# A change to a kernel

A Trainium2 kernel in raw Bass. Each change is traced through the code before it is run; then its result is given, and at the end why.

## The inputs

The reference program's inputs, by name, type and shape:

~~~text
L0_attn_x: float32 [1, 2048, 256]
L0_attn_w_qkv: float32 [768, 256]
L0_attn_w_out: float32 [256, 256]
L0_ffn_rg_w: float32 [16, 256]
L0_ffn_ru_w: float32 [16, 256]
L0_ffn_extra_scale: float32 [16]
L0_ffn_extra_bias: float32 [16]
L0_ffn_Wg: float32 [16, 176, 256]
L0_ffn_Wu: float32 [16, 176, 256]
L0_ffn_Wd: float32 [16, 256, 176]
L0_ffn_Sg: float32 [352, 256]
L0_ffn_Su: float32 [352, 256]
L0_ffn_Sd: float32 [256, 352]
L0_c: float32 [1, 256]
L0_wmod: float32 [256, 1536]
~~~

## The kernel

This version passes the check below. Parts that the changes do not touch are left out, as marked.

~~~python
from contextlib import ExitStack
import concourse.bass as bass
from concourse import mybir
P = 128
S_LEN, D = 2048, 256
HEADS, DH = 16, 16
CH = 64
KD = D // P
TILES = S_LEN // P
GROUPS = TILES // 2
NE, TOPK, FI = 16, 4, 176
FH = FI // 2
SH_I = 2 * FI
# ... lines 14 to 16 left out
ROWS = 3 * DH
VALID = 2 * ROWS
MASKS = 2 * (CH - 1)
WIN = 3 * CH
CAP = S_LEN + P
STEPS = (S_LEN * TOPK + NE * (P - 1)) // P
ONE_V = 2 * DH
# ... lines 24 to 30 stand in the diff
U32 = mybir.dt.uint32
I32 = mybir.dt.int32
ALU = mybir.AluOpType
ACT = mybir.ActivationFunctionType
AX = mybir.AxisListType
def plain(eng):
    eng.nop(nofuse=True)
# ... lines 38 to 54 left out
def runs(n, low, high=None):
    return not isinstance(n, int) or (n >= low and (high is None or n <= high))
class Chain:
    def __init__(self, eng, sem, base):
        self.eng, self.sem, self.base, self.k = eng, sem, base, 0
    def mark(self, ins):
        ins.then_inc(self.sem, 1)
        self.k += 1
        return self
    def wait(self, is_plain=False):
        self.eng.wait_ge(self.sem, self.base + self.k)
        if is_plain:
            plain(self.eng)
def attention_and_routing(nc, A, T, ctx, own):
# ... lines 69 to 72 left out
    def sem(name):
        return own.enter_context(nc.semaphore(name))
    def sems(name, n):
        return [sem(f"{name}{i}") for i in range(n)]
    ident, iota_e, pack = T["ident"], T["iota_e"], T["pack"]
# ... lines 78 to 128 left out
    pk = sb("pk", [P, 2, 2, 3 * TOPK])
    onehot = sb("onehot", [P, 2, 2, TOPK, NE])
    ohw = sb("ohw", [P, 2, TOPK, NE])
    ohs = sb("ohs", [P, 2, TOPK, NE])
# ... lines 133 to 135 left out
    slot_u = sb("slot_u", [P, 2, 2, TOPK], U32)
    X, Y = pb("X", [P, 512]), pb("Y", [P, 512])
# ... lines 138 to 140 left out
    c_ld, wm_ld, w_ld, k_ld, e_ld = sem("c_ld"), sems("wm_ld", 2), sem("w_ld"), sem("k_ld"), sem("e_ld")
    c_exp, c_dve, c_col_done = sem("c_exp"), sem("c_dve"), sem("c_col_done")
    mod_mm, mod_cp, gate_dve = sem("mod_mm"), sem("mod_cp"), sem("gate_dve")
    w_hi, w_lo, wo_dve, wo_hi, cst = sem("w_hi"), sem("w_lo"), sem("wo_dve"), sem("wo_hi"), sem("cst")
    pre_pool, kv_st = sem("pre_pool"), sem("kv_st")
    xin_ld, xres_ld = sems("xin_ld", 2), sems("xres_ld", 4)
    ln1_dve, ln1_act, ln1_mod, h1_ready = [sem(x) for x in ("ln1_dve", "ln1_act", "ln1_mod", "h1_ready")]
    th1_mm, hT_hi, hT_lo, carry = sem("th1_mm"), sem("hT_hi"), sem("hT_lo"), sem("carry")
    qk_mm, qk_hi, qk_lo, qk_st, qk_ld = [sem(x) for x in ("qk_mm", "qk_hi", "qk_lo", "qk_st", "qk_ld")]
    v_mm, v_ev = sem("v_mm"), sem("v_ev")
    s_mm, s_red, mt_mm, mt_cp = sem("s_mm"), sem("s_red"), sem("mt_mm"), sem("mt_cp")
    mm_ld = sems("mm_ld", 2)
    st_mm, exp_done, pv_mm, nrm = sem("st_mm"), sem("exp_done"), sem("pv_mm"), sem("nrm")
    to_mm, oT_hi, oT_lo, out_mm = sem("to_mm"), sem("oT_hi"), sem("oT_lo"), sem("out_mm")
    ln2_dve, ln2_act, ln2_mod, h2_ready = [sem(x) for x in ("ln2_dve", "ln2_act", "ln2_mod", "h2_ready")]
    th2_mm, h2T_hi, h2T_lo = sem("th2_mm"), sem("h2T_hi"), sem("h2T_lo")
    x1_st, h2_st, disp = sems("x1_st", 4), sems("h2_st", 4), sems("disp", 4)
    r_mm, r_act, r_dve, rank_mm, p_dve = [sem(x) for x in ("r_mm", "r_act", "r_dve", "rank_mm", "p_dve")]
    z_set = sem("z_set")
    cnt_mm, cnt_cp = sem("cnt_mm"), sem("cnt_cp")
# ... lines 161 to 163 left out
    x_t = A["x"].rearrange("(c n q) d -> n c q d", c=2, n=TILES)
# ... lines 165 to 171 left out
    def _(eng):
        eng.dma_start(c_in[:, :], A["c"]).then_inc(c_ld, 16)
        def load_in(tiles, par):
            for j, n in enumerate(tiles):
                for c in range(2):
                    src = x_t[n, c] if not isinstance(n, int) or n >= 0 else (A["x"][0:CH, :], x_t[TILES - 1, 0])[c]
# ... lines 178 to 180 left out
        eng.dma_start(wmod[:, :, 0:2 * D], A["wmod"][:, :, 0:2 * D]).then_inc(wm_ld[0], 16)
        eng.dma_start(ident[:, :], A["ident"]).then_inc(k_ld, 16)
        eng.dma_start(tri_raw[:, :, :], A["tris"]).then_inc(k_ld, 16)
        eng.dma_start(mk_raw[:, :, :], A["masks"]).then_inc(k_ld, 16)
        eng.dma_start(iota_e[:, :, :], A["iotas"]).then_inc(k_ld, 16)
# ... lines 186 to 188 left out
        for g in range(GROUPS):
            eng.dma_start(T["kv_scr"][g], kval[:, 0 if g == 0 else 1, :].bitcast(F32)).then_inc(kv_st, 16)
        eng.wait_ge(kv_st, 16 * GROUPS)
# ... lines 192 to 246 left out
        for t in range(4):
            eng.wait_ge(x1_st[t], 16 * (TILES // 4) + 16)
            eng.wait_ge(h2_st[t], 16 * (TILES // 4) + 16)
            eng.wait_ge(disp[t], 16 * TOPK * (TILES // 4) + 16)
    @block.scalar
    def _(eng):
        for j, w in enumerate(("wq", "wk", "wv", "wo")):
            eng.dma_start(w_raw[:, :, j * D:(j + 1) * D], A[w]).then_inc(w_ld, 16)
        eng.dma_start(wmod[:, :, 2 * D:6 * D], A["wmod"][:, :, 2 * D:6 * D]).then_inc(wm_ld[1], 16)
        eng.dma_start(r_raw[:, :, 0:NE], A["rg"]).then_inc(e_ld, 16)
        eng.dma_start(r_raw[:, :, NE:2 * NE], A["ru"]).then_inc(e_ld, 16)
        eng.dma_start(esc[:, 0, :], A["escale"].partition_broadcast(P)).then_inc(e_ld, 16)
        eng.dma_start(esc[:, 1, :], A["ebias"].partition_broadcast(P)).then_inc(e_ld, 16)
# ... lines 260 to 268 left out
        def hT_hi_part(g, par, bank, tiles):
# ... lines 270 to 273 left out
            for j in tiles:
                eng.activation(hT[:, par, :, 0, :, CH * (1 + j):CH * (2 + j)], v[:, j], ACT.Copy).then_inc(hT_hi, 1)
        def qk_hi_part(g):
            if not isinstance(g, int) or g >= 1:
                eng.wait_ge(qk_st, 32 * g)
            for j, (ev, bank) in enumerate(((q_ev, X), (q_ev, Y), (k_ev, X), (k_ev, Y))):
                eng.wait_ge(qk_mm, 4 * g + j + 1)
                w = ev.shape[3]
                eng.activation(ev[:, 0, j % 2, :], bank[:, 0:w], ACT.Copy).then_inc(qk_hi, 1)
        def v_out(n, t, bank):
# ... lines 284 to 286 left out
            eng.activation(VW[:, t, :, 0:2 * DH].rearrange("p h (w d) -> p w h d", w=2),
                           bank[:, :].rearrange("p (w h d) -> p w h d", w=2, h=HEADS), ACT.Copy).then_inc(v_ev, 1)
        def max_out(n, e, p2, bank):
# ... lines 290 to 292 left out
            eng.activation(mT[:, p2, :], bank[0:HEADS, 0:P], ACT.Copy).then_inc(mt_cp, 1)
# ... lines 294 to 296 left out
        eng.activation(w_hl[:, :, 0, 0:3 * D], w_raw[:, :, 0:3 * D], ACT.Copy).then_inc(w_hi, 1)
# ... lines 298 to 304 left out
        eng.activation(w_hl[:, :, 0, 3 * D:4 * D], w_raw[:, :, 3 * D:4 * D], ACT.Copy).then_inc(wo_hi, 1)
        max_out(0, 0, 0, X)
        def tile(n, t, e, i):
            m, tm = n - 1, (t - 1) % 4
            if runs(n, 1):
                eng.wait_ge(to_mm, m + 1)
                eng.activation(oT[:, 0, :, :], X[:, 0:D].rearrange("p (k x) -> p k x", k=KD), ACT.Copy).then_inc(oT_hi, 1)
# ... lines 312 to 337 left out
        def h2T_hi_part(m, tm, bank):
            eng.wait_ge(th2_mm, m + 1)
            eng.activation(h2T[:, tm, 0, :, :], bank[:, 0:D].rearrange("p (k x) -> p k x", k=KD), ACT.Copy).then_inc(h2T_hi, 1)
# ... lines 341 to 353 left out
        eng.activation(oT[:, 0, :, :], Y[:, 0:D].rearrange("p (k x) -> p k x", k=KD), ACT.Copy).then_inc(oT_hi, 1)
# ... lines 355 to 362 left out
    def _(eng):
        for t in range(4):
            for credit in (x1_st[t], h2_st[t]):
                eng.nop(nofuse=True).then_inc(credit, 16)
# ... lines 367 to 380 left out
        def ln1_modulate(g):
# ... lines 382 to 384 left out
            eng.tensor_tensor(h1t[:, :, :], xn1[:, :, :], mod[:, 1:2, :].broadcast_to([P, 2, D]), ALU.mult).then_inc(ln1_mod, 1)
# ... lines 386 to 388 left out
            eng.tensor_tensor(h1[:, :, :], h1t[:, :, :], mod[:, 0:1, :].broadcast_to([P, 2, D]), ALU.add).then_inc(h1_ready, 1)
# ... lines 390 to 397 left out
        def ln2_modulate(m, tm, im):
# ... lines 399 to 401 left out
            eng.tensor_tensor(h2t[:, :], xn2[:, :], mod[:, 3, :], ALU.mult).then_inc(ln2_mod, 1)
            eng.wait_ge(ln2_mod, m + 1)
            if runs(m, 4):
                eng.wait_ge(th2_mm, m)
                eng.wait_ge(h2_st[tm], 16 * im + 16)
                eng.wait_ge(disp[tm], 16 * TOPK * im + 16)
            eng.tensor_tensor(h2[:, tm, :], h2t[:, :], mod[:, 2, :], ALU.add).then_inc(h2_ready, 1)
# ... lines 409 to 435 left out
    def _(eng):
# ... lines 437 to 441 left out
        ch.mark(eng.tensor_scalar(c_tmp[:, 1, :], c_tmp[:, 0, :], 1.0, None, ALU.add)).wait()
        ch.mark(eng.reciprocal(c_tmp[:, 2, :], c_tmp[:, 1, :])).wait()
        ch.mark(eng.tensor_tensor(c_tmp[:, 3, :], c_in[:, :], c_tmp[:, 2, :], ALU.mult)).wait()
        for k in range(KD):
            eng.tensor_scalar(c_col[:, k, :], ones_f[:, :], c_tmp[:, 3, k:k + 1], None, ALU.mult).then_inc(c_col_done, 1)
        def rstd(ch, which, w):
            v, y, a, b = [ln_nw[:, which, i, 0:w] for i in range(4)]
            ch.mark(eng.tensor_scalar(v, ln_mv[:, which, 0:w, 1], EPS, None, ALU.add)).wait()
            ch.mark(eng.tensor_scalar(y.bitcast(I32), v.bitcast(I32), -0.5, float(0x5F3759DF), ALU.mult, ALU.add)).wait()
            for i in range(3):
                ch.mark(eng.scalar_tensor_tensor(out=a, in0=y, scalar=-0.5, in1=y, op0=ALU.mult, op1=ALU.mult)).wait()
                ch.mark(eng.tensor_tensor(b, a, v, ALU.mult)).wait()
                to = ln_rs[:, which, 0:w] if i == 2 else y
                ch.mark(eng.scalar_tensor_tensor(out=to, in0=b, scalar=1.5, in1=y, op0=ALU.add, op1=ALU.mult)).wait()
# ... lines 456 to 492 left out
        eng.tensor_scalar(mod[:, 0, :], SB[0][:, 0:D], 1.0, None, ALU.mult).then_inc(mod_cp, 1)
        eng.tensor_scalar(mod[:, 1, :], SB[0][:, D:2 * D], 1.0, None, ALU.add).then_inc(mod_cp, 1)
        eng.wait_ge(w_hi, 1)
        eng.tensor_tensor(w_hl[:, :, 1, 0:3 * D], w_raw[:, :, 0:3 * D], f(w_hl[:, :, 0, 0:3 * D]), ALU.subtract).then_inc(w_lo, 1)
# ... lines 497 to 500 left out
        for i in range(2):
            eng.tensor_copy(MM[i][0:MASKS, :].rearrange("p (h x) -> p h x", h=HEADS),
                            mk_raw[0:MASKS, 1:2, :].broadcast_to([MASKS, HEADS, P])).then_inc(cst, 1)
# ... lines 504 to 508 left out
        eng.tensor_tensor(r_hl[:, :, 1, :], r_raw[:, :, :], f(r_hl[:, :, 0, :]), ALU.subtract).then_inc(cst, 1)
# ... lines 510 to 514 left out
        eng.tensor_scalar(mod[:, 2, :], SB[1][:, D:2 * D], 1.0, None, ALU.mult).then_inc(mod_cp, 1)
        eng.tensor_scalar(mod[:, 3, :], TB[0][:, 0:D], 1.0, None, ALU.add).then_inc(mod_cp, 1)
        for i, raw in enumerate((SB[1][:, 0:D], TB[0][:, D:2 * D])):
# ... lines 518 to 521 left out
            ch.mark(eng.tensor_scalar(g_tmp[:, 1, :], raw, 0.0, 2.0, ALU.is_ge, ALU.mult)).wait()
            ch.mark(eng.tensor_tensor(g_tmp[:, 0, :], raw, g_tmp[:, 2, :], ALU.max)).wait()
            eng.scalar_tensor_tensor(out=(gates[:, 0, :], T["gb"][:, :])[i], in0=g_tmp[:, 1, :], scalar=-1.0,
                                     in1=g_tmp[:, 0, :], op0=ALU.add, op1=ALU.mult).then_inc(gate_dve, 2)
        eng.wait_ge(gate_dve, 5)
        for k in range(KD):
            eng.tensor_tensor(w_raw[:, k, 3 * D:4 * D], w_raw[:, k, 3 * D:4 * D], gates[:, 0, :], ALU.mult).then_inc(wo_dve, 1)
        eng.wait_ge(wo_hi, 1)
        eng.tensor_tensor(w_hl[:, :, 1, 3 * D:4 * D], w_raw[:, :, 3 * D:4 * D], f(w_hl[:, :, 0, 3 * D:4 * D]),
                          ALU.subtract).then_inc(w_lo, 1)
        for q in range(4):
            row_max(0, 0, q)
        def normalise(m):
# ... lines 535 to 540 left out
            for c in range(2):
                r = slice(c * CH, (c + 1) * CH)
                eng.tensor_tensor(o_n[r, :].rearrange("p (b h d) -> p b h d", b=2, h=8), v[r, :, :, c * DH:(c + 1) * DH],
                                  rden[r, :, :].unsqueeze(3).broadcast_to([CH, 2, 8, DH]), ALU.mult).then_inc(nrm, 1)
        def oT_lo_part(m, bank):
            eng.wait_ge(oT_hi, m + 1)
            eng.tensor_tensor(oT[:, 1, :, :], bank[:, 0:D].rearrange("p (k x) -> p k x", k=KD), f(oT[:, 0, :, :]),
                              ALU.subtract).then_inc(oT_lo, 1)
# ... lines 549 to 563 left out
        def h2T_lo_part(m, tm, bank):
            eng.wait_ge(h2T_hi, m + 1)
            eng.tensor_tensor(h2T[:, tm, 1, :, :], bank[:, 0:D].rearrange("p (k x) -> p k x", k=KD),
                              f(h2T[:, tm, 0, :, :]), ALU.subtract).then_inc(h2T_lo, 1)
        def b3(ap):
            return ap.unsqueeze(2).broadcast_to([P, 2, NE])
        def route_scores(g, bank):
# ... lines 571 to 573 left out
            c.mark(eng.tensor_scalar(rt[:, 1, :, :], rt[:, 0, :, :], 1.0, None, ALU.add)).wait()
            c.mark(eng.reciprocal(rt[:, 2, :, :], rt[:, 1, :, :])).wait()
            c.mark(eng.tensor_tensor(rt[:, 3, :, :], v[:, :, 0, :], rt[:, 2, :, :], ALU.mult)).wait()
            c.mark(eng.tensor_tensor(rt[:, 4, :, :], v[:, :, 1, :], rt[:, 3, :, :], ALU.mult)).wait()
            c.mark(eng.scalar_tensor_tensor(out=rt[:, 9, :, :], in0=rt[:, 4, :, :], scalar=-1.0, in1=rt[:, 4, :, :],
                                            op0=ALU.mult, op1=ALU.max)).wait()
            c.mark(eng.tensor_reduce(r_sm[:, 0, :], rt[:, 9, :, :], AX.X, ALU.max, negate=True)).wait()
            c.mark(eng.tensor_tensor(rt[:, 5, :, :], rt[:, 9, :, :], b3(r_sm[:, 0, :]), ALU.add))
            assert c.k == 7
        def route(g, par):
            c = Chain(eng, r_dve, R_OPS * g + 7)
            eng.wait_ge(r_act, 2 * g + 2)
            c.mark(eng.tensor_reduce(r_sm[:, 1, :], rt[:, 6, :, :], AX.X, ALU.add)).wait()
            c.mark(eng.reciprocal(r_sm[:, 2, :], r_sm[:, 1, :])).wait()
            c.mark(eng.tensor_tensor(rt[:, 7, :, :], rt[:, 6, :, :], b3(r_sm[:, 2, :]), ALU.mult)).wait()
# ... lines 589 to 596 left out
            c.mark(eng.tensor_scalar(pk[:, par, :, 0:TOPK], top8i[:, :, 0:TOPK], 1.0, None, ALU.mult)).wait()
            c.mark(eng.tensor_tensor(onehot[:, par], pk[:, par, :, 0:TOPK].unsqueeze(3).broadcast_to([P, 2, TOPK, NE]),
                                     iota_e[:, 0:1, :].unsqueeze(1).broadcast_to([P, 2, TOPK, NE]), ALU.is_equal))
            c.mark(eng.tensor_tensor(rt[:, 3, :, :], rt[:, 7, :, :], esc[:, 0:1, :].broadcast_to([P, 2, NE]), ALU.mult)).wait()
            c.mark(eng.tensor_scalar(rt[:, 4, :, :], rt[:, 3, :, :], 1.0, None, ALU.add)).wait()
            c.mark(eng.tensor_tensor(ohw[:, :, :, :], onehot[:, par], rt[:, 4, :, :].unsqueeze(2).broadcast_to([P, 2, TOPK, NE]),
                                     ALU.mult)).wait()
# ... lines 604 to 606 left out
            with nc.allow_low_precision(reason="zeros and ones"):
                c.mark(eng.tensor_reduce(mask_e[:, par], onehot[:, par].rearrange("p a k x -> p a x k"), AX.X, ALU.add)).wait()
            c.mark(eng.tensor_tensor(msum[:, par, 1, :], f(msum[:, par, 0, :]), f(mask_e[:, par, 0, :]), ALU.add)).wait()
            c.mark(eng.tensor_tensor(msum[:, 1 - par, 0, :], f(msum[:, par, 1, :]), f(mask_e[:, par, 1, :]), ALU.add))
            assert c.k == R_OPS - 7
        def place(g, n, par, bank, prev=None):
# ... lines 613 to 615 left out
            c.mark(eng.tensor_tensor(rank_f[:, :, :], v, iota_e[:, 1:2, :].broadcast_to([P, 2, NE]), ALU.add)).wait()
            c.mark(eng.tensor_tensor(ohs[:, :, :, :], onehot[:, par], rank_f[:, :, :].unsqueeze(2).broadcast_to([P, 2, TOPK, NE]),
                                     ALU.mult)).wait()
            c.mark(eng.tensor_reduce(pk[:, par, :, TOPK:2 * TOPK], ohs[:, :, :, :], AX.X, ALU.add)).wait()
# ... lines 620 to 623 left out
            c.mark(eng.tensor_scalar(pack[:, bass.ds(n, 2), :], pk[:, par], 1.0, None, ALU.mult)).wait()
# ... lines 625 to 661 left out
    def _(eng):
# ... lines 663 to 675 left out
        def project_qk(g, par, own_bank=True):
            eng.wait_ge(hT_lo, 2 * g + 3)
            eng.wait_ge(carry, g + 1)
            for j, bank in enumerate((X, Y, X, Y)):
                if j >= 2:
                    eng.wait_ge(qk_lo, 4 * g + j - 1)
                col = (j // 2) * D + (j % 2) * P
# ... lines 683 to 687 left out
        def project_v(n, j, par, bank):
            for c in range(2):
                win = slice(CH * j, CH * (j + 2))
# ... lines 691 to 694 left out
        def scores(n, j, par, q):
# ... lines 696 to 698 left out
            eng.matmul(bank[:, :].rearrange("p (h x) -> p h x", h=4), mask_qry[:, :],
                       mask_key[0:MASKS, :].unsqueeze(1).broadcast_to([MASKS, 4, P]), start=True, stop=True)
# ... lines 701 to 776 left out
        def tile(n, t, e, i):
# ... lines 778 to 786 left out
            if j == 0 and runs(n, 0, TILES - 3):
                eng.wait_ge(mt_cp, n + 1)
                if isinstance(n, int) and n == 0:
# ... lines 790 to 860 left out
        ranks(GROUPS - 2, 0, Y)
        eng.wait_ge(ln2_dve, L2_OPS * m + 1)
        transpose_h2(m, 3, X)
        eng.wait_ge(p_dve, P_OPS * (GROUPS - 2) + 1)
        router(GROUPS - 1, 2, Y)
        ranks(GROUPS - 1, 1, X)
        eng.wait_ge(r_dve, R_OPS * (GROUPS - 1) + 4)
        eng.matmul(Y[:, 0:NE], tri[:, 1, :], msum[:, 0, 0, :], start=True, stop=True).then_inc(cnt_mm, 1)
def experts_and_output(nc, A, T, out, ctx, own):
# ... lines 870 to 873 left out
    def sem(name):
        return own.enter_context(nc.semaphore(name))
    def sems(name, n):
        return [sem(f"{name}{i}") for i in range(n)]
    ident, iota_e, pack, count, gb = T["ident"], T["iota_e"], T["pack"], T["count"], T["gb"]
    xs, ys = T["xs_scr"], T["ys_scr"]
    NS = STEPS_RUN
    gu_raw = sb("gu_raw", [P, NE, KD, 2 * FI])
    dn_raw = sb("dn_raw", [FH, NE, 2, D])
    gu_hl = sb("gu_hl", [P, RING, KD, 2, 2 * FI], F32R)
    dn_hl = sb("dn_hl", [FH, RING, 2, 2, D], F32R)
    sgu_raw = sb("sgu_raw", [P, KD, 2, SH_I])
    sdn_raw = sb("sdn_raw", [FH, 4, D])
    sgu_hl = sb("sgu_hl", [P, KD, 2, 2, SH_I], F32R)
    sdn_hl = sb("sdn_hl", [FH, 4, 2, D], F32R)
    steps_c = sb("steps_c", [P, 1 + 2 * NE])
    tab = sb("tab", [P, 8, NE])
    tab2 = sb("tab2", [P, 2, NE, NE])
    col = sb("col", [P, 8])
    pad_i = sb("pad_i", [P, 2, NE], I32)
    step_i = sb("step_i", [1, 3, P], I32)
    g_oh = sb("g_oh", [P, TILES, TOPK, NE])
    g_sh = sb("g_sh", [P, TILES, TOPK])
    g_row = sb("g_row", [P, TILES, TOPK])
    g_idx = sb("g_idx", [P, TILES, TOPK], U32)
# ... lines 899 to 902 left out
    aT = sb("aT", [FH, 2, 2, 4, P], F32R)
# ... lines 904 to 906 left out
    y_in = sb("y_in", [P, 2, TOPK, D])
    o_st = sb("o_st", [P, 2, D])
    w_now = sb("w_now", [P, 2, TOPK])
    idx_now = sb("idx_now", [P, 2, TOPK], U32)
    XT = [pb(f"XT{i}", [P, 512]) for i in range(2)]
    GU = [pb(f"GU{i}", [P, 512]) for i in range(2)]
    HT = [pb(f"HT{i}", [P, 512]) for i in range(2)]
# ... lines 914 to 920 stand in the diff
    ht_mm, aT_hi, aT_lo = sem("ht_mm"), sem("aT_hi"), sem("aT_lo")
    y_mm, y_out = sem("y_mm"), sem("y_out")
    ys_st = sems("ys_st", 4)
    x1_ld, y_gt, fin_dve, o_out = sems("x1_ld", 2), sems("y_gt", 2), sem("fin_dve"), sems("o_out", 2)
    w_cp, idx_cp = sem("w_cp"), sem("idx_cp")
    block = ctx.enter_context(nc.Block())
    def three(eng, dst, pairs):
        for i, (l_hi, l_lo, r_hi, r_lo) in enumerate(pairs):
            for j, (a, b) in enumerate(((l_hi, r_hi), (l_lo, r_hi), (l_hi, r_lo))):
                mm = eng.matmul(dst, a, b, start=(i + j == 0), stop=(i == len(pairs) - 1 and j == 2))
        return mm
    ITEMS = NS + TILES
# ... lines 933 to 938 stand in the diff
                row = eng.value_load(pad_i[0:1, 0, bass.ds(4 * i + e, 1)], min_val=0, max_val=NE * CAP)
                eng.dma_start(xs[bass.ds(row, P), :], T["zeros"][:, :]).then_inc(pad_st, 16)
        eng.wait_ge(step_tab, 1)
        eng.wait_ge(pad_st, 16 * NE)
        def load_x(w, t):
            if runs(w, 4):
                eng.wait_ge(xt_mm, w - 3)
            row = eng.value_load(step_i[0:1, 0, bass.ds(w, 1)], min_val=0, max_val=NE * CAP)
            eng.dma_start(x_st[:, t, :], xs[bass.ds(row, P), :]).then_inc(xs_ld[t], 16)
        def store_y(w, t):
            eng.wait_ge(y_out, w + 1)
            plain(eng)
            eng.dma_start(ys[bass.ds(P * w, P), :], y_st[:, t, :]).then_inc(ys_st[t], 16)
        for t in range(4):
            load_x(t, t)
        def step(w, t, i):
            if runs(w, 2):
                store_y(w - 2, (t - 2) % 4)
            if runs(w, 0, NS - 5):
                load_x(w + 4, t)
            else:
                load_h2(w + 4 - NS, t)
        def load_h2(n, t):
            eng.wait_ge(xt_mm, NS + n - 3)
            plain(eng)
            eng.dma_start(x_st[:, t, :], T["h2_scr"][n]).then_inc(xs_ld[t], 16)
        for_steps(eng, step, NS)
        store_y(NS - 2, 2)
        store_y(NS - 1, 3)
# ... lines 968 to 982 left out
            if runs(n, 0, TILES - 5):
                load_h2(n + 4, t)
            if runs(n, 1):
                store_out(n - 1, (t - 1) % 4)
        for_tiles(eng, tile)
        store_out(TILES - 1, 3)
# ... lines 989 to 1005 stand in the diff
                eng.wait_ge(gu_mm, w - 1)
            eng.activation(xT[:, p2, 0, :, :], XT[p2][:, 0:D].rearrange("p (k x) -> p k x", k=KD), ACT.Copy).then_inc(xT_hi2, 1)
# ... lines 1008 to 1035 stand in the diff
            eng.tensor_tensor(gu_hl[:, r, :, 1, :], raw_g, gu_hl[:, r, :, 0, :].bitcast(F32), ALU.subtract).then_inc(w_split, 1)
            eng.tensor_tensor(dn_hl[:, r, :, 1, :], raw_d, dn_hl[:, r, :, 0, :].bitcast(F32), ALU.subtract).then_inc(w_split, 1)
# ... lines 1038 to 1050 stand in the diff
        with eng.Fori(1, NE // RING) as i:
            for r in range(RING):
                e = RING * i + r
                last = eng.value_load(pad_i[0:1, 1, bass.ds(e - RING, 1)], min_val=0, max_val=NS)
                eng.wait_ge(y_mm, last)
# ... lines 1056 to 1064 stand in the diff
                plain(eng)
            eng.tensor_copy(idx_now[:, t % 2, :], g_idx[:, bass.ds(n, 1), :].rearrange("p o k -> p (o k)")).then_inc(idx_cp, 1)
            eng.wait_ge(idx_cp, n + 1)
            plain(eng)
            for k in range(TOPK):
                eng.indirect_dma_start(y_in[:, t % 2, k, :], None, ys,
                                       bass.IndirectOffsetOnAxis(ap=idx_now[:, t % 2, k:k + 1], axis=0)).then_inc(y_gt[t % 2], 16)
        for_tiles(eng, tile)
    @block.vector
    def _(eng):
        c = Chain(eng, tb, 0)
        def row(i):
            return tab[:, i, :]
        n_t, cum, before, shift, pads = row(0), row(1), row(2), row(3), row(4)
        eng.wait_ge(cst_ld, 16)
        j128, ringw, part = steps_c[:, 1:1 + NE], steps_c[:, 1 + NE:1 + 2 * NE], steps_c[:, 0:1]
        e_row, e_cap = iota_e[:, 0, :], iota_e[:, 1, :]
        def over(ap, outer):
            return (ap.unsqueeze(2) if outer else ap.unsqueeze(1)).broadcast_to([P, NE, NE])
        c.mark(eng.tensor_tensor(tab2[:, 0], over(count[:, :], True), over(j128, False), ALU.is_gt)).wait()
        c.mark(eng.tensor_reduce(n_t, tab2[:, 0], AX.X, ALU.add))
        c.mark(eng.tensor_tensor(tab2[:, 1], over(e_row, False), over(e_row, True), ALU.is_le)).wait()
        c.mark(eng.tensor_tensor(tab2[:, 0], tab2[:, 1], over(n_t, False), ALU.mult)).wait()
        c.mark(eng.tensor_reduce(cum, tab2[:, 0], AX.X, ALU.add)).wait()
        c.mark(eng.tensor_tensor(before, cum, n_t, ALU.subtract))
        c.mark(eng.tensor_tensor(pads, e_cap, count[:, :], ALU.add)).wait()
        c.mark(eng.tensor_copy(pad_i[:, 0, :], pads))
        c.mark(eng.tensor_scalar(pad_i[:, 1, :], cum, 1.0, None, ALU.max))
        assert c.k == TB_PAD
        c.mark(eng.scalar_tensor_tensor(out=shift, in0=before, scalar=-float(P), in1=e_cap, op0=ALU.mult, op1=ALU.add))
        c.mark(eng.tensor_scalar(row(5), cum, part, None, ALU.is_le)).wait()
        c.mark(eng.tensor_reduce(col[:, 0:1], row(5), AX.X, ALU.add))
        c.mark(eng.tensor_tensor(row(6), row(5), ringw, ALU.mult)).wait()
        c.mark(eng.tensor_reduce(col[:, 2:3], row(6), AX.X, ALU.add))
        c.mark(eng.tensor_scalar(row(7), e_row, col[:, 0:1], None, ALU.is_equal)).wait()
        c.mark(eng.tensor_tensor(row(6), row(7), shift, ALU.mult)).wait()
        c.mark(eng.tensor_reduce(col[:, 4:5], row(6), AX.X, ALU.add)).wait()
        c.mark(eng.scalar_tensor_tensor(out=col[:, 5:6], in0=part, scalar=float(P), in1=col[:, 4:5], op0=ALU.mult, op1=ALU.add))
# ... lines 1103 to 1119 stand in the diff
                              xT[:, p2, 0, :, :].bitcast(F32), ALU.subtract).then_inc(xT_lo2, 1)
        def a_lo(w, p2, k):
            eng.wait_ge(aT_hi, w + 1)
            eng.tensor_tensor(aT[:, p2, 1, 0:k, :], HT[p2][0:FH, 0:k * P].rearrange("p (k x) -> p k x", k=k),
                              aT[:, p2, 0, 0:k, :].bitcast(F32), ALU.subtract).then_inc(aT_lo, 1)
# ... lines 1125 to 1155 stand in the diff
            eng.wait_ge(y_mm, NS + n + 1)
            eng.wait_ge(x1_ld[p2], 16 * i2 + 16)
            c.mark(eng.tensor_tensor(z_in[:, p2, :], YP[p2][:, 0:D], x1_in[:, p2, :], ALU.add)).wait()
            eng.wait_ge(y_gt[p2], 16 * TOPK * (i2 + 1))
            acc = z_in[:, p2, :]
            for k in range(TOPK):
                if k == TOPK - 1 and runs(n, 2):
                    eng.wait_ge(o_out[p2], 32 * i2)
                to = o_st[:, p2, :] if k == TOPK - 1 else z_in[:, p2, :]
                c.mark(eng.scalar_tensor_tensor(out=to, in0=y_in[:, p2, k, :], scalar=w_now[:, p2, k:k + 1],
                                                in1=acc, op0=ALU.mult, op1=ALU.add))
                if k < TOPK - 1:
                    c.wait()
            assert c.k == FIN
# ... lines 1170 to 1194 stand in the diff
        for a in range(3):
            mm = eng.matmul(YP[0][0:1, a * P:(a + 1) * P], col[:, a + 1:a + 2], ident[:, :], start=True, stop=True)
        mm.then_inc(col_mm, 1)
        eng.wait_ge(step_tab, 1)
        def transpose_x(w, t, count):
            eng.wait_ge(xs_ld[t], 16 * count)
            if runs(w, 2):
                eng.wait_ge(xT_lo2, w - 1)
            for k in range(KD):
                mm = eng.transpose(XT[t % 2][:, k * P:(k + 1) * P], x_st[:, t, k * P:(k + 1) * P], ident[:, :])
            mm.then_inc(xt_mm, 1)
        def x_pairs(p2, k):
# ... lines 1207 to 1213 stand in the diff
            three(eng, GU[p2][:, 0:2 * FI],
                  [x_pairs(p2, k) + tuple(gu_hl[:, bass.ds(slot, 1), k, hl, :].rearrange("p o x -> p (o x)") for hl in range(2))
                   for k in range(KD)]).then_inc(gu_mm, 1)
        def transpose_a(w, t, tiles):
            p2 = t % 2
            eng.wait_ge(gated, w + 1)
            if runs(w, 2):
                eng.wait_ge(aT_lo, w - 1)
            for k in range(tiles):
                mm = eng.transpose(HT[p2][0:FH, k * P:(k + 1) * P], h_act[:, p2, k * FH:(k + 1) * FH], ident[:, :])
            mm.then_inc(ht_mm, 1)
        def down(w, t, slot):
            p2 = t % 2
            eng.wait_ge(aT_lo, w + 1)
            if runs(w, 2):
                eng.wait_ge(y_out, w - 1)
            three(eng, YP[p2][:, 0:D],
                  [(aT[:, p2, 0, k, :], aT[:, p2, 1, k, :]) +
                   tuple(dn_hl[:, bass.ds(slot, 1), k, hl, :].rearrange("p o x -> p (o x)") for hl in range(2))
                   for k in range(2)]).then_inc(y_mm, 1)
# ... lines 1234 to 1249 stand in the diff
            eng.wait_ge(aT_lo, w + 1)
            if runs(n, 2):
                eng.wait_ge(fin_dve, FIN * (n - 2) + 1)
            else:
                eng.wait_ge(y_out, w - 1)
            three(eng, YP[p2][:, 0:D], [(aT[:, p2, 0, k, :], aT[:, p2, 1, k, :], sdn_hl[:, k, 0, :], sdn_hl[:, k, 1, :])
                                        for k in range(4)]).then_inc(y_mm, 1)
        def tile(n, t, e, i):
            w, p2 = NS + n, t % 2
            eng.wait_ge(xT_lo2, w + 1)
            eng.wait_ge(gated, w)
# ... lines 1261 to 1272 stand in the diff
        T = {}
        for name, shape in (("q_scr", (GROUPS, 2, 2, P, 2 * P)), ("k_scr", (GROUPS, 2, 2, P, 2 * WIN)),
                            ("kv_scr", (GROUPS, HEADS, WIN)), ("x1_scr", (TILES, P, D)), ("h2_scr", (TILES, P, D)),
                            ("xs_scr", (NE * CAP + P, D)), ("ys_scr", (STEPS_RUN * P, D))):
            T[name] = nc.dram_tensor(name, shape, F32).ap()
        for name, shape in (("ident", [P, P]), ("iota_e", [P, 2, NE]), ("gb", [P, D]), ("pack", [P, TILES, 3 * TOPK]),
                            ("count", [P, NE]), ("zeros", [P, D])):
            T[name] = keep.enter_context(nc.sbuf_tensor(name, shape, F32))
        with ExitStack() as ctx:
            attention_and_routing(nc, A, T, ctx, keep)
        with ExitStack() as ctx:
            experts_and_output(nc, A, T, out, ctx, keep)
def constants():
# ... lines 1286 to 1297 left out
    iotas = np.broadcast_to(np.stack([e, e * CAP]), (P, 2, NE))
    ring = np.where(np.arange(NE) % RING == RING - 1, 1 - RING, 1)
# ... lines 1300 to 1302 left out
def host_layout(x):
# ... lines 1304 to 1309 left out
    a = {"x": g["x"][0], "c": np.ascontiguousarray(g["c"].reshape(KD, P).T),
# ... lines 1311 to 1313 left out
         "egu": np.ascontiguousarray(np.concatenate([g["Wg"], g["Wu"]], 1).reshape(NE, 2 * FI, KD, P).transpose(3, 0, 2, 1)),
         "ed": np.ascontiguousarray(g["Wd"].reshape(NE, D, 2, FH).transpose(3, 0, 2, 1)),
         "sgu": np.ascontiguousarray(np.stack([g["Sg"], g["Su"]]).reshape(2, SH_I, KD, P).transpose(3, 2, 0, 1)),
         "sd": cols(g["Sd"], FH)}
    return a | constants()
def kernel(**inputs):
# ... lines 1320 to 1324 left out
    A = {name[3:]: nc.dram_tensor(name, a.shape, mybir.dt.from_np(a.dtype), kind="ExternalInput").ap()
         for name, a in arrays.items()}
    out = nc.dram_tensor("out_x", (S_LEN, D), F32, kind="ExternalOutput").ap()
    program(nc, A, out)
    result = run_bass_kernel_spmd(nc, [arrays], core_ids=[0])
    return np.asarray(result.results[0]["out_x"]).reshape(1, S_LEN, D)
~~~

## The check

Each version is built for the chip and then run in the instruction-level simulator with its race detector on. The run must end, and the outputs must be finite and agree with the reference within bounds. A version can fail by a data race, a semaphore race, a deadlock, NaN or inf, wrong values, a read of memory that it has not written, or a refusal by the build. The simulator fills memory that was never written with NaN and refuses most reads of bytes that still belong to an earlier tile. The race detector takes semaphore waits and drains, with what follows from them, as order. Queue order serves between TensorE's matmuls and transposes, except in the row-tile case below; on another engine it does not order a compute instruction's write after an earlier compute instruction's read, whatever the distance. It also counts as data races, when nothing orders them, two engines on one PSUM bank and 32-partition quadrant, reads included; two matmuls from different row tiles of one tiling mode into one bank and quadrant; and two Pool instructions in which different Q7 cores both read or both write the same 16 partitions, the cores being counted from each operand's start partition. A wait on an engine's compute instruction covers its earlier compute instructions. Most reads of SBUF or PSUM bytes last written under another tensor's name are refused, padding included.

## Change 1, to the kernel above

~~~diff
--- before.py
+++ after.py
@@ -24,7 +24,7 @@
 VC = ONE_V + 1
 STEPS_RUN = -(-STEPS // 4) * 4
 RING = 4
-TB_PAD, TB_COL = 9, 22
+TB_PAD, TB_COL = 9, 23
 SH_OPS, FIN = 5, 1 + TOPK
 F32 = mybir.dt.float32
 F32R = mybir.dt.float32r
@@ -914,7 +914,8 @@
     YP = [pb(f"YP{i}", [P, 512]) for i in range(2)]
     cst_ld, sh_ld, wq_ld = sem("cst_ld"), sem("sh_ld"), sems("wq_ld", 4)
     tb, col_mm, step_tab, g_tab = sem("tb"), sem("col_mm"), sem("step_tab"), sem("g_tab")
-    pad_st, w_split, sh_split = sem("pad_st"), sem("w_split"), sem("sh_split")
+    pad_st, sh_split = sem("pad_st"), sem("sh_split")
+    first_hi, first_lo, w_split = sem("first_hi"), sem("first_lo"), sem("w_split")
     xs_ld = sems("xs_ld", 4)
     xt_mm, xT_hi2, xT_lo2 = sem("xt_mm"), sem("xT_hi2"), sem("xT_lo2")
     gu_mm, silu, gated = sem("gu_mm"), sem("silu"), sem("gated")
@@ -933,6 +934,8 @@
     @block.sync
     def _(eng):
         eng.dma_start(steps_c[:, :], A["steps"]).then_inc(cst_ld, 16)
+        for t in range(4):
+            eng.nop(nofuse=True).then_inc(ys_st[t], 16)
         eng.wait_ge(tb, TB_PAD)
         with eng.Fori(0, NE // 4) as i:
             for e in range(4):
@@ -989,17 +992,12 @@
         for t in range(2):
             eng.wait_ge(o_out[t], 32 * (TILES // 2))
         for t in range(4):
-            eng.wait_ge(ys_st[t], 16 * (NS // 4))
+            eng.wait_ge(ys_st[t], 16 * (NS // 4) + 16)
         eng.wait_ge(pad_st, 16 * NE)
     @block.scalar
     def _(eng):
-        for q in range(4):
-            e = slice(4 * q, 4 * q + 4)
-            eng.dma_start(gu_raw[:, e], A["egu"][:, e]).then_inc(wq_ld[q], 16)
-            eng.dma_start(dn_raw[:, e], A["ed"][:, e]).then_inc(wq_ld[q], 16)
-            if q == 1:
-                eng.dma_start(sgu_raw[:, :, :, :], A["sgu"]).then_inc(sh_ld, 16)
-                eng.dma_start(sdn_raw[:, :, :], A["sd"]).then_inc(sh_ld, 16)
+        eng.dma_start(gu_raw[:, 0:RING], A["egu"][:, 0:RING]).then_inc(wq_ld[0], 16)
+        eng.dma_start(dn_raw[:, 0:RING], A["ed"][:, 0:RING]).then_inc(wq_ld[0], 16)
         def x_hi(w, p2):
             eng.wait_ge(xt_mm, w + 1)
             if runs(w, 2):
@@ -1008,28 +1006,45 @@
         def a_hi(w, p2, k, counts=1):
             eng.wait_ge(ht_mm, w + 1)
             eng.activation(aT[:, p2, 0, 0:k, :], HT[p2][0:FH, 0:k * P].rearrange("p (k x) -> p k x", k=k), ACT.Copy).then_inc(aT_hi, 1)
+        def raw_weights(q):
+            e = slice(RING * q, RING * (q + 1))
+            eng.dma_start(gu_raw[:, e], A["egu"][:, e]).then_inc(wq_ld[q], 16)
+            eng.dma_start(dn_raw[:, e], A["ed"][:, e]).then_inc(wq_ld[q], 16)
+        for r in range(RING):
+            eng.wait_ge(wq_ld[0], 32)
+            eng.activation(gu_hl[:, r, :, 0, :], gu_raw[:, r], ACT.Copy).then_inc(first_hi, 1)
+            eng.activation(dn_hl[:, r, :, 0, :], dn_raw[:, r], ACT.Copy).then_inc(first_hi, 1)
         x_hi(0, 0)
+        x_hi(1, 1)
         def step(w, t, i):
             p2 = t % 2
             eng.wait_ge(gu_mm, w + 1)
             if runs(w, 2):
                 eng.wait_ge(gated, w - 1)
             eng.activation(g_act[:, p2, 0:FI], GU[p2][:, 0:FI], ACT.Silu).then_inc(silu, 1)
-            x_hi(w + 1, 1 - p2)
-            if runs(w, 2):
-                eng.wait_ge(y_mm, w - 1)
-            a_hi(w, p2, 2)
+            x_hi(w + 2, p2)
+            if runs(w, 1):
+                if runs(w, 3):
+                    eng.wait_ge(y_mm, w - 2)
+                a_hi(w - 1, 1 - p2, 2)
+            if isinstance(w, int) and w < 3:
+                raw_weights(w + 1)
+            if isinstance(w, int) and w == 3:
+                eng.dma_start(sgu_raw[:, :, :, :], A["sgu"]).then_inc(sh_ld, 16)
+                eng.dma_start(sdn_raw[:, :, :], A["sd"]).then_inc(sh_ld, 16)
         for_steps(eng, step, NS)
         def tile(n, t, e, i):
             w, p2 = NS + n, t % 2
             eng.wait_ge(gu_mm, w + 1)
             eng.wait_ge(gated, w - 1)
             eng.activation(g_act[:, p2, :], GU[0][:, 0:SH_I], ACT.Silu).then_inc(silu, 1)
-            if runs(n, 0, TILES - 2):
-                x_hi(w + 1, 1 - p2)
-            eng.wait_ge(y_mm, w - 1)
-            a_hi(w, p2, 4)
+            if runs(n, 0, TILES - 3):
+                x_hi(w + 2, p2)
+            eng.wait_ge(y_mm, w - 2)
+            a_hi(w - 1, 1 - p2, 4 if runs(n, 1) else 2)
         for_tiles(eng, tile)
+        eng.wait_ge(y_mm, NS + TILES - 2)
+        a_hi(NS + TILES - 1, 1, 4)
     @block.gpsimd
     def _(eng):
         def split_lo(e, r, raw_g, raw_d):
@@ -1038,13 +1053,11 @@
         def expert(e, r, raw_g, raw_d):
             eng.tensor_copy(gu_hl[:, r, :, 0, :], raw_g).then_inc(w_split, 1)
             eng.tensor_copy(dn_hl[:, r, :, 0, :], raw_d).then_inc(w_split, 1)
-            eng.wait_ge(w_split, 4 * e + 2)
+            eng.wait_ge(w_split, 4 * (e - RING) + 3)
             if not isinstance(e, int):
                 plain(eng)
             split_lo(e, r, raw_g, raw_d)
-        for r in range(RING):
-            eng.wait_ge(wq_ld[0], 32)
-            expert(r, r, gu_raw[:, r], dn_raw[:, r])
+        eng.nop(nofuse=True).then_inc(w_split, 1)
         eng.wait_ge(tb, TB_PAD)
         for q in range(1, NE // RING):
             eng.wait_ge(wq_ld[q], 32)
@@ -1056,9 +1069,19 @@
                 plain(eng)
                 expert(e, r, gu_raw[:, bass.ds(e, 1)].rearrange("p e k x -> p (e k) x"),
                        dn_raw[:, bass.ds(e, 1)].rearrange("p e k x -> p (e k) x"))
+        eng.wait_ge(sh_ld, 32)
+        c2 = Chain(eng, sh_split, 0)
+        c2.mark(eng.tensor_copy(sgu_hl[:, :, 0, :, :], sgu_raw[:, :, :, :]))
+        c2.mark(eng.tensor_tensor(sdn_raw[:, :, :], sdn_raw[:, :, :], gb[0:FH, :].unsqueeze(1).broadcast_to([FH, 4, D]),
+                                  ALU.mult)).wait()
+        c2.mark(eng.tensor_copy(sdn_hl[:, :, 0, :], sdn_raw[:, :, :]))
+        c2.mark(eng.tensor_tensor(sgu_hl[:, :, 1, :, :], sgu_raw[:, :, :, :], sgu_hl[:, :, 0, :, :].bitcast(F32),
+                                  ALU.subtract)).wait()
+        c2.mark(eng.tensor_tensor(sdn_hl[:, :, 1, :], sdn_raw[:, :, :], sdn_hl[:, :, 0, :].bitcast(F32), ALU.subtract))
+        assert c2.k == SH_OPS
         eng.wait_ge(g_tab, 1)
         for t in range(4):
-            eng.wait_ge(ys_st[t], 16 * (NS // 4))
+            eng.wait_ge(ys_st[t], 16 * (NS // 4) + 16)
         def tile(n, t, e, i):
             if runs(n, 2):
                 eng.wait_ge(fin_dve, FIN * (n - 1))
@@ -1103,17 +1126,23 @@
         c.mark(eng.tensor_scalar(col[:, 6:7], col[:, 0:1], float(NE), float(NE * CAP), ALU.is_ge, ALU.mult)).wait()
         c.mark(eng.tensor_tensor(col[:, 7:8], col[:, 5:6], col[:, 6:7], ALU.add)).wait()
         c.mark(eng.tensor_scalar(col[:, 1:2], col[:, 7:8], float(NE * CAP), None, ALU.min))
-        c.mark(eng.tensor_scalar(col[:, 3:4], col[:, 0:1], 1.0, float(NE), ALU.add, ALU.min))
+        c.mark(eng.tensor_scalar(col[:, 6:7], col[:, 0:1], float(1 - RING), 0.0, ALU.add, ALU.max)).wait()
+        c.mark(eng.tensor_scalar(col[:, 3:4], col[:, 6:7], float(NE - RING), 4.0, ALU.min, ALU.mult))
         assert c.k == TB_COL
         eng.wait_ge(col_mm, 1)
         eng.tensor_copy(step_i[:, :, :], YP[0][0:1, 0:3 * P].rearrange("p (a x) -> p a x", a=3)).then_inc(step_tab, 1)
-        c.mark(eng.tensor_tensor(g_oh[:, :, :, :], pack[:, :, 0:TOPK].unsqueeze(3).broadcast_to([P, TILES, TOPK, NE]),
-                                 e_row.unsqueeze(1).unsqueeze(1).broadcast_to([P, TILES, TOPK, NE]), ALU.is_equal)).wait()
-        c.mark(eng.tensor_tensor(g_oh[:, :, :, :], g_oh[:, :, :, :],
-                                 shift.unsqueeze(1).unsqueeze(1).broadcast_to([P, TILES, TOPK, NE]), ALU.mult)).wait()
-        c.mark(eng.tensor_reduce(g_sh[:, :, :], g_oh[:, :, :, :], AX.X, ALU.add)).wait()
-        c.mark(eng.tensor_tensor(g_row[:, :, :], pack[:, :, TOPK:2 * TOPK], g_sh[:, :, :], ALU.subtract)).wait()
-        eng.tensor_copy(g_idx[:, :, :], g_row[:, :, :]).then_inc(g_tab, 1)
+        for r in range(RING):
+            eng.wait_ge(first_hi, 2 * r + 2)
+            eng.tensor_tensor(gu_hl[:, r, :, 1, :], gu_raw[:, r], gu_hl[:, r, :, 0, :].bitcast(F32), ALU.subtract).then_inc(first_lo, 1)
+            eng.tensor_tensor(dn_hl[:, r, :, 1, :], dn_raw[:, r], dn_hl[:, r, :, 0, :].bitcast(F32), ALU.subtract).then_inc(first_lo, 1)
+        def gather_rows():
+            c.mark(eng.tensor_tensor(g_oh[:, :, :, :], pack[:, :, 0:TOPK].unsqueeze(3).broadcast_to([P, TILES, TOPK, NE]),
+                                     e_row.unsqueeze(1).unsqueeze(1).broadcast_to([P, TILES, TOPK, NE]), ALU.is_equal)).wait()
+            c.mark(eng.tensor_tensor(g_oh[:, :, :, :], g_oh[:, :, :, :],
+                                     shift.unsqueeze(1).unsqueeze(1).broadcast_to([P, TILES, TOPK, NE]), ALU.mult)).wait()
+            c.mark(eng.tensor_reduce(g_sh[:, :, :], g_oh[:, :, :, :], AX.X, ALU.add)).wait()
+            c.mark(eng.tensor_tensor(g_row[:, :, :], pack[:, :, TOPK:2 * TOPK], g_sh[:, :, :], ALU.subtract)).wait()
+            eng.tensor_copy(g_idx[:, :, :], g_row[:, :, :]).then_inc(g_tab, 1)
         def x_lo(w, p2):
             eng.wait_ge(xT_hi2, w + 1)
             eng.tensor_tensor(xT[:, p2, 1, :, :], XT[p2][:, 0:D].rearrange("p (k x) -> p k x", k=KD),
@@ -1125,31 +1154,23 @@
         def y_gate(w, t, i):
             eng.wait_ge(y_mm, w + 1)
             if runs(w, 4):
-                eng.wait_ge(ys_st[t], 16 * i)
+                eng.wait_ge(ys_st[t], 16 * i + 16)
             eng.tensor_tensor(y_st[:, t, :], YP[t % 2][:, 0:D], gb[:, :], ALU.mult).then_inc(y_out, 1)
         x_lo(0, 0)
+        x_lo(1, 1)
+        gather_rows()
         def step(w, t, i):
             p2 = t % 2
             eng.wait_ge(silu, w + 1)
             if runs(w, 2):
                 eng.wait_ge(ht_mm, w - 1)
             eng.tensor_tensor(h_act[:, p2, 0:FI], GU[p2][:, FI:2 * FI], g_act[:, p2, 0:FI], ALU.mult).then_inc(gated, 1)
-            x_lo(w + 1, 1 - p2)
+            x_lo(w + 2, p2)
+            if runs(w, 2):
+                y_gate(w - 2, (t - 2) % 4, i if t >= 2 else i - 1)
             if runs(w, 1):
-                y_gate(w - 1, (t - 1) % 4, i if t else i - 1)
-            a_lo(w, p2, 2)
+                a_lo(w - 1, 1 - p2, 2)
         for_steps(eng, step, NS)
-        y_gate(NS - 1, 3, NS // 4 - 1)
-        eng.wait_ge(sh_ld, 32)
-        c2 = Chain(eng, sh_split, 0)
-        c2.mark(eng.tensor_copy(sgu_hl[:, :, 0, :, :], sgu_raw[:, :, :, :]))
-        c2.mark(eng.tensor_tensor(sdn_raw[:, :, :], sdn_raw[:, :, :], gb[0:FH, :].unsqueeze(1).broadcast_to([FH, 4, D]),
-                                  ALU.mult)).wait()
-        c2.mark(eng.tensor_copy(sdn_hl[:, :, 0, :], sdn_raw[:, :, :]))
-        c2.mark(eng.tensor_tensor(sgu_hl[:, :, 1, :, :], sgu_raw[:, :, :, :], sgu_hl[:, :, 0, :, :].bitcast(F32),
-                                  ALU.subtract)).wait()
-        c2.mark(eng.tensor_tensor(sdn_hl[:, :, 1, :], sdn_raw[:, :, :], sdn_hl[:, :, 0, :].bitcast(F32), ALU.subtract))
-        assert c2.k == SH_OPS
         def finish(n, t, i2):
             p2 = t % 2
             c = Chain(eng, fin_dve, FIN * n)
@@ -1170,25 +1191,26 @@
         def weights(n, p2):
             eng.tensor_scalar(w_now[:, p2, :], pack[:, bass.ds(n, 1), 2 * TOPK:3 * TOPK].rearrange("p o k -> p (o k)"), 1.0,
                               None, ALU.mult).then_inc(w_cp, 1)
+        def finish_tile(m, t, i2):
+            weights(m, t % 2)
+            eng.wait_ge(w_cp, m + 1)
+            finish(m, t, i2)
         def tile(n, t, e, i):
             w, p2 = NS + n, t % 2
             eng.wait_ge(silu, w + 1)
             eng.wait_ge(ht_mm, w - 1)
             eng.tensor_tensor(h_act[:, p2, :], GU[1][:, 0:SH_I], g_act[:, p2, :], ALU.mult).then_inc(gated, 1)
-            if runs(n, 0, TILES - 2):
-                x_lo(w + 1, 1 - p2)
-            a_lo(w, p2, 4)
-            if runs(n, 1):
-                finish_prev(n, t, e, i)
-        def finish_prev(n, t, e, i):
-            m = n - 1
-            weights(m, (t - 1) % 2)
-            eng.wait_ge(w_cp, n)
-            finish(m, (t - 1) % 4, e - (0 if t % 2 else 1))
+            if runs(n, 0, TILES - 3):
+                x_lo(w + 2, p2)
+            if isinstance(n, int) and n < 2:
+                y_gate(w - 2, (t - 2) % 4, NS // 4 - 1)
+            a_lo(w - 1, 1 - p2, 4 if runs(n, 1) else 2)
+            if runs(n, 2):
+                finish_tile(n - 2, (t - 2) % 4, e - 1)
         for_tiles(eng, tile)
-        weights(TILES - 1, 1)
-        eng.wait_ge(w_cp, TILES)
-        finish(TILES - 1, 3, GROUPS - 1)
+        a_lo(NS + TILES - 1, 1, 4)
+        for n in (TILES - 2, TILES - 1):
+            finish_tile(n, n % 4, GROUPS - 1)
     @block.tensor
     def _(eng):
         eng.wait_ge(tb, TB_COL)
@@ -1207,7 +1229,7 @@
             return xT[:, p2, 0, k, :], xT[:, p2, 1, k, :]
         def gate_up(w, t, slot, need):
             p2 = t % 2
-            eng.wait_ge(w_split, need)
+            eng.wait_ge(w_split, need + 1)
             eng.wait_ge(xT_lo2, w + 1)
             if runs(w, 2):
                 eng.wait_ge(gated, w - 1)
@@ -1234,16 +1256,20 @@
         def load_entry(a, w, most):
             return eng.value_load(step_i[0:1, a, bass.ds(w, 1)], min_val=0, max_val=most)
         transpose_x(0, 0, 1)
+        transpose_x(1, 1, 1)
+        eng.wait_ge(first_lo, 2 * RING)
+        slots = {}
         def step(w, t, i):
-            need = load_entry(2, w, NE)
-            slot = load_entry(1, w, RING - 1)
-            gate_up(w, t, slot, 4 * need)
-            transpose_x(w + 1, (t + 1) % 4, (i + 1) + (1 if t == 3 else 0))
+            need = load_entry(2, w, 4 * (NE - RING))
+            slots[t] = load_entry(1, w, RING - 1)
+            gate_up(w, t, slots[t], need)
+            before = slots[t - 2] if t >= 2 else load_entry(1, w - 2, RING - 1) if runs(w, 2) else None
+            transpose_x(w + 2, (t + 2) % 4, (i + 1) + (1 if t >= 2 else 0))
+            if runs(w, 2):
+                down(w - 2, (t - 2) % 4, before)
             if runs(w, 1):
-                down(w - 1, (t - 1) % 4, load_entry(1, w - 1, RING - 1))
-            transpose_a(w, t, 2)
+                transpose_a(w - 1, (t - 1) % 4, 2)
         for_steps(eng, step, NS)
-        down(NS - 1, 3, load_entry(1, NS - 1, RING - 1))
         eng.wait_ge(sh_split, SH_OPS)
         def shared_down(n, t):
             w, p2 = NS + n, t % 2
@@ -1261,12 +1287,16 @@
             for u in range(2):
                 mm = three(eng, GU[u][:, 0:SH_I], [x_pairs(p2, k) + (sgu_hl[:, k, 0, u, :], sgu_hl[:, k, 1, u, :]) for k in range(KD)])
             mm.then_inc(gu_mm, 1)
-            if runs(n, 0, TILES - 2):
-                transpose_x(w + 1, (t + 1) % 4, NS // 4 + (i + 1) + (1 if t == 3 else 0))
-            if runs(n, 1):
-                shared_down(n - 1, (t - 1) % 4)
-            transpose_a(w, t, 4)
+            if runs(n, 0, TILES - 3):
+                transpose_x(w + 2, (t + 2) % 4, NS // 4 + (i + 1) + (1 if t >= 2 else 0))
+            if runs(n, 2):
+                shared_down(n - 2, (t - 2) % 4)
+            else:
+                down(w - 2, (t - 2) % 4, load_entry(1, w - 2, RING - 1))
+            transpose_a(w - 1, (t - 1) % 4, 4 if runs(n, 1) else 2)
         for_tiles(eng, tile)
+        transpose_a(NS + TILES - 1, 3, 4)
+        shared_down(TILES - 2, 2)
         shared_down(TILES - 1, 3)
 def program(nc, A, out):
     with ExitStack() as keep:
~~~

### Trace

1. The hunks, in order.
- `TB_COL` 22 to 23: TensorE's wait on `tb`.
- New semaphores `first_hi`, `first_lo`.
- Sync: a credit of 16 on each `ys_st[t]` by nop; its final wait gains 16.
- Scalar: loads experts 0..3 first and writes their hi parts into `gu_hl`, `dn_hl`; `x_hi` runs two ahead, `a_hi` one behind; `raw_weights(1..3)` and the shared loads move into steps 0..3.
- Pool: the `w_split` wait becomes `4*(e-RING)+3` after a nop credit of 1; the first four experts leave; the shared split (`sh_split`) arrives; the `ys_st` wait gains 16.
- Vector: `col[:, 3:4]` is built in two ops through `col[:, 6:7]`; lo parts of the first experts; `gather_rows`; `y_gate` waits `16*i+16`; `x_lo` two ahead, `y_gate` two behind, `a_lo` one behind, `finish` two behind.
- Tensor: `w_split >= need+1`, wait on `first_lo`; transposes two ahead, `down` two behind, `transpose_a` one behind.

2. Constants. STEPS = (8192 + 16·127)//128 = 79, so NS = 80. The chain on `tb` has 9 marks at `TB_PAD`, then 18 after `col[:, 5:6]`. The old tail made 19..22; the new tail makes 19..23, which matches `TB_COL = 23`.

3. The new write of `col[:, 6:7]`. The chain on VectorE, with mark numbers:
- 19: `tensor_scalar(col[:, 6:7], col[:, 0:1], ... is_ge, mult)).wait()` writes col 6.
- 20: `tensor_tensor(col[:, 7:8], col[:, 5:6], col[:, 6:7], ALU.add)).wait()` reads col 6, and the wait is `tb >= 20`.
- 21: `col[:, 1:2]` from col 7, no wait.
- 22: the new write of col 6.
Is the write at 22 ordered after the read at 20? The `.wait()` on 20 stands between them, so yes. Mark 21 touches cols 1 and 7 only. Mark 23 reads col 6 after the `.wait()` on 22. The old content of `col[:, 3:4]` has no earlier reader.

4. The value of `need`. col 3 = min(max(e−3, 0), 12)·4. Expert 0..3 gives 0; expert 4 gives 4; expert 15 gives 48; idle steps (e = 16) give 48, within `4 * (NE - RING)`. Pool's `w_split`: credit 1, expert 4 copies to 3 and waits `4*0+3 = 3`, lo parts to 5. `gate_up` for expert 4 waits 4+1 = 5; for expert 15, 49 = 1 + 48. The counts agree. Experts 0..3 are covered by `eng.wait_ge(first_lo, 2 * RING)`, and Vector's lo ops wait `first_hi >= 2r+2`, which follows `wq_ld[0] >= 32`.

5. Ring refill against the later `down`. Pool waits `y_mm >= last`, with `last = max(cum[e-4], 1)`, before it overwrites slot r. TensorE's step w issues `gate_up(w)` before `down(w-2)`, so on entry to step w only downs 0..w−3 are issued and `y_mm` can reach w−2. The first step of expert e is w = cum[e−1]. Progress needs cum[e−1] − 2 ≥ cum[e−4]: experts e−3..e−1 must hold at least two steps together. The mean is 8192/16 = 512 tokens an expert, about four steps each. This depends on the routing of the input, and only a strongly skewed routing would hang.

6. Pool's waits on `wq_ld[1..3]`. Pool waits for all three before the ring loop, and Scalar issues them at the ends of steps 0, 1, 2, provided `w` is a Python int there. `for_steps` is left out, so which trips it peels is not visible. If TensorE meets expert 4 at step 2 or sooner, Scalar's step 2 waits `gu_mm >= 3` for ever; this needs cum[3] ≤ 2, again extreme skew. The shared loads at step 3 meet Pool's `sh_ld >= 32` after the ring, and TensorE waits `sh_split >= 5` after the steps.

7. `XT` and `xT`, two ahead. `transpose_x(w+2)` writes XT[w%2] after `xT_lo2 >= w+1`, which is `x_lo(w)`, itself after `x_hi(w)`. `x_hi(w+2)` writes `xT[:, p2, 0]` after `gu_mm >= w+1`, so `gate_up(w)` has read it; `x_lo(w+2)` follows via `xT_hi2 >= w+3`. Counts on `xs_ld`: w=0 gives slot 2, count 1; w=2 gives slot 0, count 2; w=79 (i=19) gives slot 1, count 21, the load `load_h2(1, 1)`. Tile n=0 gives slot 2, count 21; n=13 gives slot 3, count 20+4 = 24 for item 95, and 95//4+1 = 24. All match.

8. Sync against the new lag. Sync step w does `store_y(w-2)`, needing `y_out >= w-1`, given by Vector's step w, then `load_x(w+4)`, needing `xt_mm >= w+1`. TensorE needs item w+4 at step w+2. No cycle forms. After the loop `store_y(78)` and `store_y(79)` need Vector tiles 0 and 1, which need `x_lo(82)` and `x_lo(83)`; those loads were issued in Sync steps 78 and 79. Lines 968 to 982 of Sync's tile are left out.

9. `aT`, `HT`, `h_act`. `a_hi(w-1)` overwrites aT[(w−1)%2], last read by `down(w-3)`; the wait `y_mm >= w-2` covers it, and also `a_lo(w-3)` through `aT_lo >= w-2` in that down. `transpose_a(v)` waits `aT_lo >= v-1` before writing HT. Vector's gate at step w waits `ht_mm >= w-1`, given in TensorE step w−1. Final `a_hi(95)` waits `y_mm >= 94`, given in tile 15. Item 79 keeps k=2 on all three engines if n=0 is a peeled int; `n < 2` needs n=1 peeled as well.

10. `YP` and `y_st`. `down(v)` waits `y_out >= v-1`, given in Vector's step v, which needs only work of TensorE step v. `y_gate(4)` at w=6 (t=2, i=1) waits `ys_st[0] >= 32`: credit plus `store_y(0)`. `y_gate(6)` at w=8 (i−1 = 1) waits `ys_st[2] >= 32`, matching `store_y(2)`. In a loop trip with w−2 below 4 the credit meets 16. Items 78, 79 wait 16·19+16 = 320. The credit nops precede every store on Sync's queue, and a wait of 16 can be met only by the credit, since store t follows `y_gate(t)`. `shared_down(0)` waits `y_out >= 79`; `shared_down(2)` waits `fin_dve >= 1`, given in Vector tile 2 before TensorE tile 4.

11. `finish_tile(n-2, .., e-1)`. With e = n//2, as the old `e - (0 if t % 2 else 1)` implies, (n−2)//2 = e−1; the tail uses 7 for 14 and 15. `weights(m)` rewrites `w_now[:, m%2]`, read last by the final op of `finish(m-2)`; the waits inside `finish(m-1)` on `fin_dve` cover it. Pool's tile n waits `fin_dve >= FIN*(n-1)`, given in Vector tile n, and its gather is first needed in tile n+2.

12. The shared split on Pool. All operands are SBUF, starting at partition 0; no PSUM is touched. Reads after writes have waits: `sdn_raw` after mark 2, both hi parts after marks 2 and 4. Pool already writes F32R through the same two ops in `expert`, and both scalar copies into F32R match `x_hi`. No buffer grows.

13. Weighing. No printed line shows a certain fault. The riskiest new access is the reuse of `col[:, 6:7]`, closed by the `.wait()` on mark 20, with the ring refill next, closed by `eng.wait_ge(y_mm, last)`. The possible faults are a hang from skewed routing, and a hang or build refusal tied to the peeling and registers of the unseen loop helpers. The forecast is a pass.

Verdict before the run: it passes the check (chance of passing: 66 in 100).

### Result

The version deadlocked.

~~~text
DeadlockException: Deadlock detected!
simulate(): machine quiescent with 5 timeline(s) still parked — deadlock:
  Core 0: PE waits for PL, PL waits for PE.
  The program has branches, so an instruction said to be still to come may never run.
  Core 0: PE is stuck at I-7805 (RegisterAlu, just before kernel.py:931): w_split (Sem195) is 37 and must be >= 41. PL I-6301 (TensorCopy, kernel.py:1054) adds 1 on each pass of its loop, and PL is stuck in that loop at I-6341; 15 more instructions would add to it.
  Core 0: PL is stuck at I-6341 (EventSemaphore, just before kernel.py:1054): y_mm (Sem209) is 35 and must be >= 36. PE I-7764 (Matmult, kernel.py:931) adds 1 on each pass of its loop, and PE is stuck in that loop at I-7805; 21 more instructions would add to it.
  Core 0: SP is stuck at I-5637 (EventSemaphore, just before kernel.py:954): y_out (Sem210) is 35 and must be >= 36. DVE I-6840 (TensorTensor, kernel.py:1158) adds 1 on each pass of its loop, and DVE is stuck in that loop at I-6846; 9 more instructions would add to it.
  Core 0: ACT is stuck at I-6068 (EventSemaphore, just before kernel.py:1024): gu_mm (Sem203) is 37 and must be >= 38. PE I-7707 (Matmult, kernel.py:931) adds 1 on each pass of its loop, and PE is stuck in that loop at I-7805; 19 more instructions would add to it.
  Core 0: DVE is stuck at I-6846 (EventSemaphore, just before kernel.py:1167): silu (Sem204) is 37 and must be >= 38. ACT I-6054 (Activation, kernel.py:1024) adds 1 on each pass of its loop, and ACT is stuck in that loop at I-6068; 19 more instructions would add to it.
~~~

## Trying a fix

Step 5 found it: PE, with gu_mm 37, wants w_split 41 for expert 13; PL wants y_mm 36, and it is 35. down(35) stands behind gate_up(37). Issuing down(w-2) ahead of gate_up(w) restores the earlier one-step margin and keeps the two-step lag.

~~~diff
--- before.py
+++ after.py
@@ -1261,11 +1261,11 @@
         slots = {}
         def step(w, t, i):
+            before = slots[t - 2] if t >= 2 else load_entry(1, w - 2, RING - 1) if runs(w, 2) else None
+            if runs(w, 2):
+                down(w - 2, (t - 2) % 4, before)
             need = load_entry(2, w, 4 * (NE - RING))
             slots[t] = load_entry(1, w, RING - 1)
             gate_up(w, t, slots[t], need)
-            before = slots[t - 2] if t >= 2 else load_entry(1, w - 2, RING - 1) if runs(w, 2) else None
             transpose_x(w + 2, (t + 2) % 4, (i + 1) + (1 if t >= 2 else 0))
-            if runs(w, 2):
-                down(w - 2, (t - 2) % 4, before)
             if runs(w, 1):
                 transpose_a(w - 1, (t - 1) % 4, 2)
~~~

At step 37 down(35) can raise y_mm to 36 before the wait on w_split. It needs a_lo(35) from step 36, whose inputs all precede gate_up(37), so no new cycle forms. Experts 14 and 15 have expert 13's step as margin. The main risk is a fault in the tiles, which the run never reached, with partly unseen Sync waits. A pass is likelier. Chance of passing: 77 in 100.

The patched version passed the check.

The run confirms that the new order frees the slot in time for this routing (not run on a chip). The patch cures the deadlock that the run met. It gives up an overlap: `down(w - 2, ...)` waits for `a_lo(w - 2, ...)` before `gate_up(w, ...)` is issued. Three empty experts in a row just ahead of a used expert numbered 4 or more would still hang, as before the change. The patch also leaves a second hang that the change brought in: with `raw_weights` tied to the first steps, a routing with cum[3] ≤ 2 and a used expert from 4 on at step 2 or sooner likely deadlocks, as step 6 says. The loads of the kernel before the change stood ahead of all steps.

## Why change 1 failed

The rule comes from the code. With `down(w - 2, ...)` behind `gate_up(w, ...)`, the refill needs cum[e−1] − 2 ≥ cum[e−4]. In the run, expert 13 begins at step 37, so cum[12] is 37, and Pool waits for cum[9] = 36: experts 10 to 12 hold one step together, and 35 is less than 36. The same Pool wait stands in the kernel before the change, where step w issued `down(w - 1, ...)` after `gate_up(w, ...)`. At that `gate_up(w, ...)`, `y_mm` could reach w − 1, so one step over three experts was enough wherever cum[e−4] is at least 1.

These are unsatisfiable semaphore waits, which the Trainium skill's "Debugging Trainium Hangs" names as a cause of hangs, so a chip given this routing would hang as well (not run).

The trace in hindsight. Step 5 derived the condition, then closed it with "only a strongly skewed routing would hang". It assumed from the mean of 512 tokens an expert that every expert holds about four steps. Nothing in the printed code bounds `n_t` away from 0: it is a plain `tensor_reduce` of `count > j128`. The printed clamp `tensor_scalar(pad_i[:, 1, :], cum, 1.0, None, ALU.max)` shows that the code already allowed for a cum of 0. The step also never compared the change with the old lag, which needed one step over three experts where the new code needs two. Step 13 then called the refill "closed by `eng.wait_ge(y_mm, last)`". That wait closes the race, but it is one side of the deadlock. The hang on `wq_ld` in step 6 did not occur, since the run got well past expert 4.

To carry over. When a change delays a consumer that frees a ring slot, and the producer waits on a count computed from the data, test the new progress inequality at the smallest counts the code allows, including empty experts, not at the mean.
